# A change to a kernel

A Trainium2 kernel in Tile for eight cores. Each change is traced through the code before it is run; then its result is given, and at the end why.

## The inputs

From the reference program:

~~~python
kernel_name = 'mk_seq_preln_d1_jaxref_r4_206d28'
~~~

The reference program's inputs, by name, type and shape, before any split over the cores:

~~~text
L0_attn_x: bfloat16 [8, 1024, 256]
L0_attn_Wqkv: bfloat16 [256, 768]
L0_attn_Wo: bfloat16 [256, 256]
L0_attn_bo: bfloat16 [256]
L0_ffn_cn_w1: bfloat16 [256, 256]
L0_ffn_cn_b1: bfloat16 [256]
L0_ffn_cn_w2: bfloat16 [256, 128]
L0_ffn_cn_b2: bfloat16 [128]
L0_ffn_cn_w3: bfloat16 [128, 64]
L0_ffn_cn_b3: bfloat16 [64]
L0_ffn_cn_w4: bfloat16 [64, 1]
L0_ffn_cn_b4: bfloat16 [1]
L0_ffn_gc_w1: bfloat16 [256, 128]
L0_ffn_gc_b1: bfloat16 [128]
L0_ffn_gc_w2: bfloat16 [128, 64]
L0_ffn_gc_b2: bfloat16 [64]
L0_ffn_gc_w3: bfloat16 [64, 1]
L0_ffn_gc_b3: bfloat16 [1]
L0_ffn_adaptive_range: bfloat16 [1]
~~~

## The kernel

This version passes the check below.

~~~python
from contextlib import ExitStack
import ml_dtypes
import numpy as np
from concourse import bass, mybir
from concourse.libnrt import get_dma_mask_from_physical, logical_to_physical_core_id, PhysicalAddress
BF = mybir.dt.bfloat16
F32 = mybir.dt.float32
ACT = mybir.ActivationFunctionType
ALU = mybir.AluOpType
T, C, H, D = 1024, 256, 16, 16
G = 4
EPS = 1e-5
def input_shard_spec():
    return {"L0_attn_x": (("core_a", "core_b", "hbm"), None, None)}
def _constants():
    half = D // 2
    inv = 1.0 / 10000.0 ** (np.arange(half, dtype=np.float64) / half)
    ang = np.arange(T, dtype=np.float64)[None, :] * inv[:, None]
    cos = np.repeat(np.cos(ang), 2, axis=0)
    sin = np.repeat(np.sin(ang), 2, axis=0)
    sin[0::2] *= -1.0
    trig = np.tile(np.concatenate([cos, sin], axis=0), (4, 1))
    bf = ml_dtypes.bfloat16
    return trig.astype(bf), np.eye(128).astype(bf)
def kernel(tc, ins, outs):
    nc = tc.nc
    out = outs[0]
    trig_np, eye_np = _constants()
    trig_d = nc.inline_tensor(trig_np, name="c_trig")
    eye_d = nc.inline_tensor(eye_np, name="c_eye")
    I = {k.replace("L0_", ""): v for k, v in ins.items()}
    with (
        tc.sbuf_pool(name="const", bufs=1) as cp,
        tc.sbuf_pool(name="work", bufs=3) as wp,
        tc.psum_pool(name="ps", bufs=1) as pp,
        ExitStack() as stack,
    ):
        sp = stack.enter_context(tc.psum_pool(name="scores", bufs=3))
        nc.scalar.preload_act_table_set("natural_log_exp_and_others")
        xv = I["attn_x"][0].rearrange("(t p) c -> p t c", p=128)
        x = cp.tile([128, 8, C], BF, name="x")
        nc.sync.dma_start(out=x[:, 0:4, :], in_=xv[:, 0:4, :])
        wqkv = cp.tile([128, 2, 768], BF, name="wqkv")
        nc.scalar.dma_start(out=wqkv[:], in_=I["attn_Wqkv"][:, :].rearrange("(k p) n -> p k n", p=128))
        eye = cp.tile([128, 128], BF, name="eye")
        nc.sync.dma_start(out=eye[:], in_=eye_d[:, :])
        trig = cp.tile([128, T], BF, name="trig")
        nc.scalar.dma_start(out=trig[:], in_=trig_d[:, :])
        nc.sync.dma_start(out=x[:, 4:8, :], in_=xv[:, 4:8, :])
        def load(key, shape, view):
            t = cp.tile(shape, BF, name="w_" + key)
            nc.sync.dma_start(out=t[:], in_=view)
            return t
        wo = load("wo", [128, 2, C], I["attn_Wo"][:, :].rearrange("(k p) n -> p k n", p=128))
        w1 = load("w1", [128, 2, C], I["ffn_cn_w1"][:, :].rearrange("(k p) n -> p k n", p=128))
        w2 = load("w2", [128, 2, 128], I["ffn_cn_w2"][:, :].rearrange("(k p) n -> p k n", p=128))
        w3 = load("w3", [128, 64], I["ffn_cn_w3"][:, :])
        w4 = cp.tile([128, 2], BF, name="w4")
        nc.gpsimd.memset(w4[:], 0.0)
        b3 = cp.tile([128, 1], BF, name="b3")
        for j in range(2):
            nc.sync.dma_start(out=w4[64 * j : 64 * j + 64, j : j + 1], in_=I["ffn_cn_w4"][:, :])
            nc.sync.dma_start(
                out=b3[64 * j : 64 * j + 64, :], in_=I["ffn_cn_b3"][:].rearrange("(p o) -> p o", o=1)
            )
        b1 = load("b1", [128, 2], I["ffn_cn_b1"][:].rearrange("(k p) -> p k", p=128))
        b2 = load("b2", [128, 1], I["ffn_cn_b2"][:].rearrange("(p o) -> p o", o=1))
        b4 = load("b4", [128, 1], I["ffn_cn_b4"][:].partition_broadcast(128))
        g1 = load("g1", [128, 2, 128], I["ffn_gc_w1"][:, :].rearrange("(k p) n -> p k n", p=128))
        g2 = load("g2", [128, 64], I["ffn_gc_w2"][:, :])
        g3 = load("g3", [64, 1], I["ffn_gc_w3"][:, :])
        gb1 = load("gb1", [128, 1], I["ffn_gc_b1"][:].rearrange("(p o) -> p o", o=1))
        gb2 = load("gb2", [64, 1], I["ffn_gc_b2"][:].rearrange("(p o) -> p o", o=1))
        gb3 = load("gb3", [128, 1], I["ffn_gc_b3"][:].partition_broadcast(128))
        ar = load("ar", [128, 1], I["ffn_adaptive_range"][:].partition_broadcast(128))
        bo = load("bo", [128, C], I["attn_bo"][:].partition_broadcast(128))
        wq = cp.tile([128, 2, H, 32], BF, name="wq")
        wk = cp.tile([128, 2, H, 32], BF, name="wk")
        V = cp.tile([128, 8, H, 32], BF, name="V")
        xn = cp.tile([128, 8, C], BF, name="xn")
        xnT = cp.tile([128, 2, T], BF, name="xnT")
        Qa = cp.tile([128, G, T], BF, name="Qa")
        Ka = cp.tile([128, G, T], BF, name="Ka")
        Kr = cp.tile([128, G, T], BF, name="Kr")
        On = cp.tile([128, 8, C], BF, name="On")
        recs = cp.tile([128, 8, H], F32, name="recs")
        OT = cp.tile([128, 2, T], BF, name="OT")
        xb = cp.tile([128, 8, C], F32, name="xb")
        x1 = cp.tile([128, 8, C], F32, name="x1")
        x0 = cp.tile([128, 8, C], BF, name="x0")
        x0T = cp.tile([128, 2, T], BF, name="x0T")
        j0 = cp.tile([128, 8, C], BF, name="j0")
        n0 = cp.tile([128, 8, C], BF, name="n0")
        AB = cp.tile([128, 8, 2 * C], BF, name="AB")
        warm = cp.tile([128, 512], BF, name="warm")
        one = cp.tile([128, 1], BF, name="one")
        nc.gpsimd.memset(one[:], 1.0)
        ones = cp.tile([128, 1], BF, name="ones")
        nc.gpsimd.memset(ones[:], 1.0 / T)
        eps = cp.tile([128, 1], F32, name="eps")
        nc.gpsimd.memset(eps[:], EPS)
        tri = cp.tile([128, 2, 128], BF, name="tri")
        nc.gpsimd.memset(tri[:], 1.0)
        nc.gpsimd.affine_select(
            tri[:], tri[:], pattern=[[0, 2], [1, 128]], compare_op=ALU.is_ge, fill=0.0, base=0, channel_multiplier=-1
        )
        vcopy = nc.vector.tensor_copy
        def ln_stats(src, t0, n):
            mv = wp.tile([128, n, 2], F32, name="bnmv", bufs=3)
            for i in range(n):
                st = wp.tile([128, 6], F32, name="bnst", bufs=3)
                nc.vector.bn_stats(st[:], src[:, t0 + i, :])
                nc.vector.bn_aggr(mv[:, i, :], st[:])
            return mv
        def ln_apply(src, dst, t0, n, mv):
            r = wp.tile([128, n], F32, name="rstd", bufs=3)
            nc.scalar.activation(r[:], mv[:, :, 1], ACT.Ln, bias=eps[:])
            nc.scalar.activation(r[:], r[:], ACT.Exp, scale=-0.5)
            for i in range(n):
                nc.vector.tensor_scalar(
                    dst[:, t0 + i, :], src[:, t0 + i, :], mv[:, i, 0:1], r[:, i : i + 1], ALU.subtract, ALU.mult
                )
        misc_from = [(pp, "misc", 1)]
        I32 = mybir.dt.int32
        def ln_newton(src, dst, t0, n, mv, between={}):
            u = wp.tile([128, n], F32, name="nv", bufs=3)
            nc.vector.tensor_scalar(u[:], mv[:, :, 1], EPS, 0.5, ALU.add, ALU.mult)
            y = wp.tile([128, n], F32, name="ny", bufs=3)
            nc.vector.tensor_scalar(y[:].bitcast(I32), u[:].bitcast(I32), 1, None, ALU.logical_shift_right)
            nc.vector.tensor_scalar(y[:].bitcast(I32), y[:].bitcast(I32), -1, 0x5F3759DF - (1 << 22), ALU.mult, ALU.add)
            t = wp.tile([128, n], F32, name="nt", bufs=3)
            for it in range(2):
                nc.vector.tensor_tensor(t[:], y[:], y[:], ALU.mult)
                if it + 1 in between:
                    between[it + 1]()
                nc.vector.tensor_tensor(t[:], t[:], u[:], ALU.mult)
                nc.vector.scalar_tensor_tensor(y[:], t[:], 1.5, y[:], ALU.subtract, ALU.mult)
            for i in range(n):
                nc.vector.tensor_scalar(
                    dst[:, t0 + i, :], src[:, t0 + i, :], mv[:, i, 0:1], y[:, i : i + 1], ALU.subtract, ALU.mult
                )
        def misc(shape, dt, name):
            pool, tag, bufs = misc_from[0]
            return pool.tile(shape, dt, name=name, tag=tag, bufs=bufs)
        def transposes(src, dstT, t0, n, eng):
            ps = misc([128, 2, n, 128], BF, "tp")
            for i in range(n):
                for k in range(2):
                    nc.tensor.transpose(ps[:, k, i, :], src[:, t0 + i, k * 128 : (k + 1) * 128], eye[:])
            eng(dstT[:, :, t0 * 128 : (t0 + n) * 128], ps[:].rearrange("p k a b -> p k (a b)"))
        def project(w, dst, g, qt, ps):
            sl = slice(qt * 512, (qt + 1) * 512)
            for k in range(2):
                nc.tensor.matmul(
                    ps, w[:, k, 4 * g : 4 * g + 4, :].rearrange("p h d -> p (h d)"), xnT[:, k, sl],
                    start=(k == 0), stop=(k == 1),
                )
            nc.vector.tensor_tensor(dst[:, g, sl], ps, trig[:, sl], ALU.mult)
        swap = [i ^ 16 for i in range(32)]
        def rotate_k(g, c0, w):
            ks = wp.tile([128, 512], BF, name="ks", bufs=2)
            nc.vector.stream_shuffle(ks[:, 0:w], Ka[:, g, c0 : c0 + w], mask=swap)
            nc.vector.tensor_tensor(Kr[:, g, c0 : c0 + w], Ka[:, g, c0 : c0 + w], ks[:, 0:w], ALU.add)
        def project_k(g, qt, ps):
            project(wk, Ka, g, qt, ps)
            rotate_k(g, qt * 512, 512)
        def values(t, n, ps, eng):
            for j in range(n):
                for k in range(2):
                    nc.tensor.matmul(
                        ps[:, j, :], xnT[:, k, (t + j) * 128 : (t + j + 1) * 128], wqkv[:, k, 512:768],
                        start=(k == 0), stop=(k == 1),
                    )
            eng(V[:, t : t + n, :, 0:16], ps.rearrange("p j (h d) -> p j h d", d=16))
        def f_q(g, qt):
            return lambda: project(wq, Qa, g, qt, misc([128, 512], F32, "qp")[:])
        def f_k(g, qt):
            return lambda: project_k(g, qt, misc([128, 512], F32, "kp")[:])
        def f_v(t):
            return lambda: values(t, 2, misc([128, 2, C], F32, "vp")[:], vcopy)
        def units(qt):
            d = 4 * qt
            u = [[(kb, 0, 512, 0)] for kb in range(d)]
            return u + [[(d, 0, 512, 0)], [(d + 1, 128, 384, 0), (d + 3, 384, 128, 384)], [(d + 2, 256, 256, 0)]]
        order = [(0, 0), (1, 0), (0, 1), (1, 1), (2, 0), (3, 0), (2, 1), (3, 1)]
        steps = [(g, qt, u, i) for g, qt in order for i, u in enumerate(units(qt))]
        Ps, Os, osbs = {}, {}, {}
        def scores(s, pair):
            g, qt, unit, _ = steps[s]
            S = sp.tile([128, 2, 512], F32, name="S", tag="S", bufs=3)
            P = wp.tile([128, 2, 512], BF, name="P", bufs=8)
            Ps[s, pair] = P
            for kb, c0, w, off in unit:
                for j in range(2):
                    r = 32 * (2 * pair + j)
                    nc.tensor.matmul(
                        S[:, j, off : off + w],
                        Kr[r : r + 32, g, kb * 128 : (kb + 1) * 128],
                        Qa[r : r + 32, g, qt * 512 + c0 : qt * 512 + 512],
                        start=True, stop=True, skip_group_check=True,
                    )
            width = sum(u[2] for u in unit)
            nc.scalar.activation(P[:, :, 0:width], S[:, :, 0:width], ACT.Exp, scale=D**-0.5)
            for kb, c0, w, off in unit:
                if kb >= 4 * qt and s >= len(steps) - 2:
                    blk = P[:, :, off : off + 128]
                    nc.vector.tensor_tensor(blk, blk, tri[:], ALU.mult)
                elif kb >= 4 * qt:
                    blk = P[:, :, off : off + 128]
                    nc.gpsimd.affine_select(
                        blk, blk, pattern=[[0, 2], [1, 128]], compare_op=ALU.is_ge, fill=0.0,
                        base=0, channel_multiplier=-1,
                    )
        def weighted(s):
            g, qt, unit, i = steps[s]
            if i == 0:
                Os[g, qt] = pp.tile([128, 512], F32, name="O", tag="O", bufs=1)
            O = Os[g, qt]
            n = len(units(qt))
            for kb, c0, w, off in unit:
                for pair in range(2):
                    P = Ps[s, pair]
                    for j in range(2):
                        h = 2 * pair + j
                        nc.tensor.matmul(
                            O[32 * h : 32 * h + 32, c0:512], V[:, kb, 4 * g + h, :], P[:, j, off : off + w],
                            start=(i == 0), stop=(i == n - 1), skip_group_check=True,
                            tile_position=(0, 32 * h),
                        )
            return i == n - 1
        def normalize(g, t, osb, n):
            ps = misc([128, n, 4, 32], BF, "ot")
            for i in range(n):
                nc.tensor.transpose(
                    ps[:, i, :, :].rearrange("p h d -> p (h d)"), osb[:, i * 128 : (i + 1) * 128], eye[:]
                )
            rec = recs[:, t : t + n, 4 * g : 4 * g + 4].unsqueeze(3)
            nc.vector.reciprocal(rec, ps[:, :, :, 16:17])
            nc.vector.tensor_tensor(
                On[:, t : t + n, 64 * g : 64 * g + 64].rearrange("p t (h d) -> p t h d", d=16),
                ps[:, :, :, 0:16], rec.to_broadcast([128, n, 4, 16]), ALU.mult,
            )
        def flip(k, t, n, eng):
            ps = misc([128, n, 128], BF, "flip")
            for i in range(n):
                nc.tensor.transpose(ps[:, i, :], On[:, t + i, k * 128 : (k + 1) * 128], eye[:])
            eng(OT[:, k, t * 128 : (t + n) * 128], ps[:].rearrange("p a b -> p (a b)"))
        def finish_group(g, qt):
            osbs[g, qt] = wp.tile([128, 512], BF, name="osb", bufs=2)
            vcopy(osbs[g, qt][:], Os[g, qt][:])
        def out_proj(t, ks, dst):
            ps = misc([128, 2, C], F32, "yp")
            for j in range(2):
                for k in ks:
                    nc.tensor.matmul(
                        ps[:, j, :], OT[:, k, (t + j) * 128 : (t + j + 1) * 128], wo[:, k, :],
                        start=(k == ks[0]), stop=(k == ks[-1]),
                    )
            nc.vector.tensor_tensor(dst[:, t : t + 2, :], ps[:], xb[:, t : t + 2, :], ALU.add)
        def twist(t):
            q = [x0[:, t : t + 2, 64 * m : 64 * m + 64] for m in range(4)]
            z = [j0[:, t : t + 2, 64 * m : 64 * m + 64] for m in range(4)]
            nc.gpsimd.tensor_copy(z[0], q[2])
            nc.gpsimd.tensor_scalar(z[1], q[3], -1.0, None, ALU.mult)
            nc.gpsimd.tensor_scalar(z[2], q[0], -1.0, None, ALU.mult)
            nc.gpsimd.tensor_copy(z[3], q[1])
            nc.vector.tensor_scalar(n0[:, t : t + 2, :], x0[:, t : t + 2, :], -1.0, None, ALU.mult)
        def f_ab(t, eng):
            def go():
                ps = misc([128, 2 * C], F32, "abp")
                for k in range(2):
                    nc.tensor.matmul(
                        ps[:], x0T[:, k, t * 128 : (t + 1) * 128], wAB[:, k, :], start=(k == 0), stop=(k == 1)
                    )
                eng(AB[:, t, :], ps[:])
            return go
        gparts = [cp.tile([128, 2], F32, name=f"gs{i}") for i in range(2)]
        th0 = cp.tile([128, 4], F32, name="th0")
        def gsum(t0):
            ps = misc([128, 2], F32, "gm")
            for t in range(t0, t0 + 4):
                for k in range(2):
                    nc.tensor.matmul(
                        ps[:, k : k + 1], x0[:, t, k * 128 : (k + 1) * 128], ones[:],
                        start=(t == t0 and k == 0), stop=(t == t0 + 3), skip_group_check=True,
                    )
            nc.vector.tensor_copy(gparts[t0 // 4][:], ps[:])
        mvs = {}
        def first_half():
            def stats(t):
                out_proj(t, [0, 1], x1)
                mvs[t] = ln_stats(x1, t, 2)
            def apply(t):
                ln_apply(x1, x0, t, 2, mvs[t])
                twist(t)
            return stats, apply
        for dst, off, copy in ((wk, 256, nc.gpsimd.tensor_copy), (wq, 0, nc.gpsimd.tensor_copy)):
            src = wqkv[:, :, off : off + 256]
            for k in range(2):
                copy(dst[:, k, :, 0:16], src[:, k, :].rearrange("p (h d) -> p h d", d=16))
                s5 = src[:, k, :].rearrange("p (h i two) -> p h i two", i=8, two=2)
                d5 = dst[:, k, :, 16:32].rearrange("p h (i two) -> p h i two", two=2)
                copy(d5[:, :, :, 0], s5[:, :, :, 1])
                copy(d5[:, :, :, 1], s5[:, :, :, 0])
        nc.gpsimd.memset(V[:, :, :, 16:32], 1.0)
        def s_half():
            return sp.tile([128, 2, 512], F32, name="kq0", tag="S", bufs=3)[:, 0, :]
        def rstd(mv, n):
            r = wp.tile([128, n], F32, name="rstd", bufs=3)
            nc.scalar.activation(r[:], mv[:, :, 1], ACT.Ln, bias=eps[:])
            nc.scalar.activation(r[:], r[:], ACT.Exp, scale=-0.5)
            return r
        def shift(mv, r, n):
            nb = wp.tile([128, n], F32, name="nmean", bufs=3)
            nc.vector.scalar_tensor_tensor(nb[:], mv[:, :, 0], -1.0, r[:], ALU.mult, ALU.mult)
            return nb
        def apply_act(t, nb, r, i):
            nc.scalar.activation(
                xn[:, t, :], x[:, t, :], ACT.Identity, bias=nb[:, i : i + 1], scale=r[:, i : i + 1]
            )
        def apply_dve(t, mv, r, i):
            nc.vector.tensor_scalar(
                xn[:, t, :], x[:, t, :], mv[:, i, 0:1], r[:, i : i + 1], ALU.subtract, ALU.mult
            )
        def stats_into(mv, i, t):
            st = wp.tile([128, 6], F32, name="bnst", bufs=3)
            nc.vector.bn_stats(st[:], x[:, t, :])
            nc.vector.bn_aggr(mv[:, i, :], st[:])
        def flip_xn(t, n, dsts):
            for i in range(n):
                for k in range(2):
                    nc.tensor.transpose(dsts[k][:, i * 128 : (i + 1) * 128], xn[:, t + i, k * 128 : (k + 1) * 128], eye[:])
        def s_bf(name):
            return sp.tile([128, 2, 512], BF, name=name, tag="S", bufs=3)
        def start():
            nc.vector.memset(warm[:], 0.0)
            wps = misc([128, 512], F32, "warmp")
            for _ in range(11):
                nc.tensor.matmul(wps[:], warm[:, 0:128], warm[:], start=True, stop=True)
            mv = [wp.tile([128, 2, 2], F32, name=f"mv{i}", bufs=1) for i in range(4)]
            stats_into(mv[0], 0, 0)
            stats_into(mv[0], 1, 1)
            r0 = rstd(mv[0], 2)
            stats_into(mv[1], 0, 2)
            nb0 = shift(mv[0], r0, 2)
            stats_into(mv[1], 1, 3)
            apply_act(0, nb0, r0, 0)
            r1 = rstd(mv[1], 2)
            apply_act(1, nb0, r0, 1)
            for i in range(2):
                apply_dve(2 + i, mv[1], r1, i)
            ta, tb = misc([128, 512], BF, "tp0"), s_bf("tp1")[:, 0, :]
            flip_xn(0, 4, (ta, tb))
            stats_into(mv[2], 0, 4)
            nc.scalar.copy(xnT[:, 0, 0:512], ta[:])
            vcopy(xnT[:, 1, 0:512], tb)
            stats_into(mv[2], 1, 5)
            r2 = rstd(mv[2], 2)
            kp, qp = s_half(), s_half()
            for w, p in ((wk, kp), (wq, qp)):
                for k in range(2):
                    nc.tensor.matmul(
                        p, w[:, k, 0:4, :].rearrange("p h d -> p (h d)"), xnT[:, k, 0:512], start=(k == 0), stop=(k == 1)
                    )
            nc.vector.tensor_tensor(Ka[:, 0, 0:128], kp[:, 0:128], trig[:, 0:128], ALU.mult)
            rotate_k(0, 0, 128)
            nb2 = shift(mv[2], r2, 2)
            nc.vector.tensor_tensor(Qa[:, 0, 0:512], qp, trig[:, 0:512], ALU.mult)
            for i in range(2):
                apply_act(4 + i, nb2, r2, i)
            nc.vector.tensor_tensor(Ka[:, 0, 128:512], kp[:, 128:512], trig[:, 128:512], ALU.mult)
            scores(0, 0)
            scores(0, 1)
            rotate_k(0, 128, 384)
            project(wq, Qa, 1, 0, pp.tile([128, 512], F32, name="q10", tag="O", bufs=1)[:])
            project_k(1, 0, misc([128, 512], F32, "k10")[:])
            scores(1, 0)
            scores(1, 1)
            for i in range(2):
                stats_into(mv[3], i, 6 + i)
            scores(2, 0)
            values(0, 2, pp.tile([128, 2, C], F32, name="v0", tag="O", bufs=1)[:], vcopy)
            scores(2, 1)
            r3 = rstd(mv[3], 2)
            values(2, 2, misc([128, 2, C], F32, "v2")[:], vcopy)
            scores(3, 0)
            scores(3, 1)
            for i in range(2):
                apply_dve(6 + i, mv[3], r3, i)
        sgn = cp.tile([128, 1], F32, name="sgn")
        nc.gpsimd.memset(sgn[0:64, :], 1.0)
        nc.gpsimd.memset(sgn[64:128, :], -1.0)
        wAB = cp.tile([128, 2, 2 * C], BF, name="wAB")
        for k in range(2):
            nc.gpsimd.tensor_copy(wAB[:, k, 0:C], w1[:, k, :])
        nc.gpsimd.tensor_scalar(wAB[:, 0, C:], w1[:, 1, :], sgn[:], -1.0, ALU.mult, ALU.mult)
        nc.gpsimd.tensor_scalar(wAB[:, 1, C:], w1[:, 0, :], sgn[:], None, ALU.mult)
        g3r = cp.tile([64, 128], BF, name="g3r")
        nc.gpsimd.tensor_copy(g3r[:], g3[:].to_broadcast([64, 128]))
        b4h = cp.tile([128, 1], F32, name="b4h")
        nc.gpsimd.tensor_scalar(b4h[:], b4[:], 0.5, None, ALU.mult)
        gb3h = cp.tile([128, 1], F32, name="gb3h")
        nc.gpsimd.tensor_scalar(gb3h[:], gb3[:], 0.5, None, ALU.mult)
        c3 = cp.tile([128, 1], F32, name="c3")
        nc.gpsimd.tensor_scalar(c3[:], ar[:], 0.3, None, ALU.mult)
        c7 = cp.tile([128, 1], F32, name="c7")
        nc.gpsimd.tensor_scalar(c7[:], ar[:], 0.7, None, ALU.mult)
        mine = cp.tile([128, 8, C], BF, name="mine")
        cA = cp.tile([128, 1], F32, name="cA")
        def global_net():
            gm = wp.tile([128, 2], BF, name="gmean")
            nc.vector.tensor_tensor(gm[:], gparts[0][:], gparts[1][:], ALU.add)
            yield "PE", 0.05, 0.0
            ps = misc([128, 1], F32, "gh1")
            for k in range(2):
                nc.tensor.matmul(ps[:], g1[:, k, :], gm[:, k : k + 1], start=(k == 0), stop=(k == 1))
            yield "ACT", 0.15, 0.0
            gh1 = wp.tile([128, 1], BF, name="gh1s")
            nc.scalar.activation(gh1[:], ps[:], ACT.Gelu, bias=gb1[:])
            yield "PE", 0.03, 0.0
            ps = misc([64, 1], F32, "gh2")
            nc.tensor.matmul(ps[:], g2[:], gh1[:], start=True, stop=True)
            yield "ACT", 0.15, 0.0
            gh2 = wp.tile([64, 1], BF, name="gh2s")
            nc.scalar.activation(gh2[:], ps[:], ACT.Gelu, bias=gb2[:])
            yield "PE", 0.03, 0.0
            ps = misc([128, 1], F32, "gh3")
            nc.tensor.matmul(ps[:], g3r[:], gh2[:], start=True, stop=True)
            yield "ACT", 0.15, 0.0
            thg = wp.tile([128, 1], F32, name="thg")
            nc.scalar.activation(thg[:], ps[:], ACT.Tanh, bias=gb3h[:], scale=0.5)
            yield "DVE", 0.15, 0.0
            nc.vector.tensor_scalar(cA[:], thg[:], c7[:], 0.1, ALU.mult, ALU.add)
        chunks = [(0, 2), (2, 2), (4, 2), (6, 2), (0, 4)]
        def net(c, cyc):
            t0, n = chunks[c]
            w, half = 128 * n, 64 * n
            h1 = wp.tile([128, 2, 512], BF, name="h1", bufs=4)
            p1 = 0.19 * n
            yield "PE", 2 * p1, 0.16 * n if cyc else 0.0
            h1p = []
            for m in range(2):
                ps = fp.tile([128, 512], F32, name="h1p", tag="f", bufs=6)
                h1p.append(ps)
                if cyc == 0:
                    for k in range(2):
                        nc.tensor.matmul(
                            ps[:, 0:w], w1[:, k, m * 128 : (m + 1) * 128], x0T[:, k, t0 * 128 : t0 * 128 + w],
                            start=(k == 0), stop=(k == 1),
                        )
                else:
                    for i in range(n):
                        for q, d in enumerate(state[c, "diag"][i]):
                            nc.tensor.matmul(
                                ps[:, i * 128 : (i + 1) * 128],
                                AB[:, t0 + i, q * C + m * 128 : q * C + (m + 1) * 128], d,
                                start=(q == 0), stop=(q == 1), skip_group_check=True,
                            )
            yield "ACT", 0.3 + 0.22 * n, p1
            for m in range(2):
                nc.scalar.activation(h1[:, m, 0:w], h1p[m][:, 0:w], ACT.Gelu, bias=b1[:, m : m + 1])
            yield "PE", 0.19 * n, 0.09 * n
            ps = fp.tile([128, 512], F32, name="h2p", tag="f", bufs=6)
            for k in range(2):
                nc.tensor.matmul(ps[:, 0:w], w2[:, k, :], h1[:, k, 0:w], start=(k == 0), stop=(k == 1))
            yield "ACT", 0.15 + 0.11 * n, 0.0
            h2 = wp.tile([128, 512], BF, name="h2", bufs=4)
            nc.scalar.activation(h2[:, 0:w], ps[:, 0:w], ACT.Gelu, bias=b2[:])
            yield "PE", 0.1 * n, 0.0
            ps = fp.tile([128, 260], F32, name="h3p", tag="f", bufs=6)
            for j in range(2):
                nc.tensor.matmul(
                    ps[64 * j : 64 * j + 64, 0:half], w3[:], h2[:, j * half : (j + 1) * half], start=True, stop=True,
                    skip_group_check=True, tile_position=(0, 64 * j),
                )
            yield "ACT", 0.15 + 0.055 * n, 0.0
            h3 = wp.tile([128, 256], BF, name="h3", bufs=4)
            nc.scalar.activation(h3[:, 0:half], ps[:, 0:half], ACT.Gelu, bias=b3[:])
            yield "PE", 0.05, 0.0
            for i in range(n // 2):
                nc.tensor.matmul(
                    ps[:, 256 + i : 256 + n : n // 2], h3[:, i * 128 : (i + 1) * 128], w4[:], start=True, stop=True,
                    skip_group_check=True,
                )
            yield "ACT", 0.15, 0.0
            th = th0 if c == 4 else wp.tile([128, n], F32, name=f"th{n}", bufs=4)
            nc.scalar.activation(th[:], ps[:, 256 : 256 + n], ACT.Tanh, bias=b4h[:], scale=0.5)
            state[c, "th"] = th[:]
        def update(c, cyc):
            t0, n = chunks[c]
            def small(name):
                return wp.tile([128, n], F32, name=f"{name}{n}", bufs=4)
            cn = small("cn")
            nc.vector.tensor_scalar(cn[:], state[c, "th"], c3[:], cA[:], ALU.mult, ALU.add)
            if cyc == 2:
                for i in range(n):
                    base, js = state[c, "pre"][i]
                    nc.vector.scalar_tensor_tensor(
                        mine[:, t0 + i, :], js, cn[:, i : i + 1], base, ALU.mult, ALU.add
                    )
                return
            if cyc == 0:
                state[c, "c1"] = cn
                vs = (None, cn)
            else:
                c1 = state[c, "c1"]
                a, b, t = small("a"), small("b"), small("t")
                nc.vector.tensor_tensor(t[:], cn[:], c1[:], ALU.mult)
                nc.vector.tensor_tensor(b[:], cn[:], c1[:], ALU.add)
                nc.vector.tensor_scalar(a[:], t[:], -1.0, 1.0, ALU.mult, ALU.add)
                vs = state[c, "ab"] = (a, b)
            ds = []
            for i in range(n):
                dd = []
                for v in vs:
                    if v is None:
                        dd.append(eye[:])
                        continue
                    d = wp.tile([128, 128], BF, name="diag", bufs=16)
                    nc.vector.tensor_scalar(d[:], eye[:], v[:, i : i + 1], None, ALU.mult)
                    dd.append(d[:])
                ds.append(dd)
            state[c, "diag"] = ds
        def prefinal(c):
            t0, n = chunks[c]
            state[c, "pre"] = []
            for i in range(0, n, 2):
                yield "PE", 0.75, 0.0
                js = pp.tile([128, 2, C], F32, name="js", tag=("O", "misc")[c % 2], bufs=1)
                s2 = fp.tile([128, 2, C], F32, name="s2", tag="f", bufs=6)
                for dst, u, v in ((s2, x0, j0), (js, j0, n0)):
                    if dst is js:
                        yield "PE", 0.75, 0.2
                    for j in range(2):
                        da, db = state[c, "diag"][i + j]
                        nc.tensor.matmul(
                            dst[:, j, :], da, u[:, t0 + i + j, :], start=True, stop=False, skip_group_check=True
                        )
                        nc.tensor.matmul(
                            dst[:, j, :], db, v[:, t0 + i + j, :], start=False, stop=True, skip_group_check=True
                        )
                yield "DVE", 0.6, 0.9
                base = wp.tile([128, 2, C], F32, name="base", bufs=4)
                nc.vector.tensor_tensor(base[:], s2[:], x1[:, t0 + i : t0 + i + 2, :], ALU.add)
                state[c, "pre"] += [(base[:, j, :], js[:, j, :]) for j in range(2)]
        bad = cp.tile([1, 1], mybir.dt.int32, name="bad")
        DEN_MIN, DEN_MAX = 1e-20, 1e25
        low = cp.tile([128, 8 * H], F32, name="low")
        good = cp.tile([128, 8 * H], BF, name="good")
        def check_ranges():
            r = recs[:].rearrange("p t h -> p (t h)")
            return (
                lambda: nc.vector.tensor_scalar(low[:], r, 1.0 / DEN_MIN, None, ALU.is_le),
                lambda: nc.vector.scalar_tensor_tensor(good[:], r, 1.0 / DEN_MAX, low[:], ALU.is_ge, ALU.mult),
            )
        def count_bad():
            ps = misc([1, 8 * H], F32, "goods")
            nc.tensor.matmul(ps[:], one[:], good[:], start=True, stop=True)
            total = wp.tile([1, 1], F32, name="total", bufs=1)
            nc.vector.reduce_sum(total[:], ps[:], axis=mybir.AxisListType.X)
            nc.vector.tensor_scalar(bad[:], total[:], -1.0, float(128 * 8 * H), ALU.mult, ALU.add)
        def exact_softmax():
            span = 896 + T
            spare = AB[:].rearrange("p t c -> p (t c)")
            after = spare[:, 2048 : 2048 + span]
            before = j0[:].rearrange("p t c -> p (t c)")[:, 0:span]
            for m, base, step, cm in ((after, 896, -1, 1), (before, -896, 1, -1)):
                nc.gpsimd.memset(m, 0.0)
                nc.gpsimd.affine_select(
                    m, m, pattern=[[step, span]], compare_op=ALU.is_ge, fill=-1e30, base=base, channel_multiplier=cm
                )
            zero = wp.tile([128, 128], BF, name="zero", bufs=1)
            nc.gpsimd.memset(zero[:], 0.0)
            pick = spare[:, 0:2048].rearrange("p (h m) -> p h m", h=H)
            vcopy(pick, eye[:, 0:H].unsqueeze(2).to_broadcast([128, H, 128]))
            maxT = n0[:].rearrange("p t c -> p (t c)")[:, 0:T]
            rows = wp.tile([128, 4], F32, name="rows", bufs=1)
            nc.gpsimd.memset(rows[:], 0.0)
            for j in range(4):
                nc.gpsimd.memset(rows[32 * j : 32 * j + 32, j : j + 1], 1.0)
            ds = bass.ds
            with tc.For_i(0, 8, hint_engines=()) as t:
                top = wp.tile([128, 2, H], F32, name="top", bufs=2)
                with tc.For_i(0, G, hint_engines=()) as g:
                    for j in range(4):
                        qz = wp.tile([128, 128], BF, name="qz", bufs=4)
                        nc.vector.tensor_scalar(
                            qz[:], Qa[:, ds(g, 1), ds(t * 128, 128)].squeeze(1), rows[:, j : j + 1], None, ALU.mult
                        )
                        for half in range(2):
                            hs = slice(half * 512, half * 512 + 512)
                            ps = misc([128, 512], F32, "rowmax")
                            nc.tensor.matmul(ps[:], qz[:], Kr[:, ds(g, 1), hs].squeeze(1), start=True, stop=True)
                            nc.vector.tensor_tensor(
                                ps[:], ps[:], after[:, ds(896 + half * 512 - t * 128, 512)], ALU.add
                            )
                            nc.vector.reduce_max(
                                top[:, half : half + 1, ds(4 * g + j, 1)].squeeze(1), ps[:], axis=mybir.AxisListType.X
                            )
                neg = wp.tile([128, 128], BF, name="neg", bufs=2)
                nc.vector.memset(neg[:], 0.0)
                nc.vector.tensor_tensor(top[:, 0, :], top[:, 0, :], top[:, 1, :], ALU.max)
                nc.vector.tensor_scalar(neg[:, 0:H], top[:, 0, :], -1.0, None, ALU.mult)
                ps = misc([128, 128], BF, "maxp")
                nc.tensor.transpose(ps[:], neg[:], eye[:])
                vcopy(maxT[:, ds(t * 128, 128)], ps[:])
            O = [pp.tile([128, 512], F32, name="Ox", tag=tag, bufs=1) for tag in ("O", "misc")]
            with tc.For_i(0, G, hint_engines=()) as g:
                for qt in range(2):
                    nc.tensor.matmul(
                        O[qt][:], zero[:], trig[:, 0:512], start=True, stop=False, skip_group_check=True
                    )
                with tc.For_i(0, 8, hint_engines=()) as kb:
                    vb = wp.tile([128, 4, 32], BF, name="vb", bufs=2)
                    vcopy(vb[:], V[:, ds(kb, 1), ds(4 * g, 4), :].squeeze(1))
                    kz = wp.tile([128, 4, 128], BF, name="kz", bufs=2)
                    for j in range(4):
                        nc.vector.tensor_scalar(
                            kz[:, j, :], Kr[:, ds(g, 1), ds(kb * 128, 128)].squeeze(1), rows[:, j : j + 1], None, ALU.mult
                        )
                    for qt in range(2):
                        qs = slice(qt * 512, qt * 512 + 512)
                        for h in range(4):
                            r = 32 * h
                            ps = misc([128, 512], F32, "Sx")
                            nc.tensor.matmul(
                                ps[:], kz[:, h, :], Qa[:, ds(g, 1), qs].squeeze(1),
                                start=True, stop=False, skip_group_check=True,
                            )
                            nc.tensor.matmul(
                                ps[:], pick[:, ds(4 * g + h, 1), :].squeeze(1), maxT[:, qs], start=False, stop=True,
                                skip_group_check=True,
                            )
                            nc.vector.tensor_tensor(
                                ps[:], ps[:], before[:, ds(896 + qt * 512 - kb * 128, 512)], ALU.add
                            )
                            P = wp.tile([128, 512], BF, name="Px", bufs=4)
                            nc.scalar.activation(P[:], ps[:], ACT.Exp, scale=D**-0.5)
                            nc.tensor.matmul(
                                O[qt][r : r + 32, :], vb[:, h, :], P[:],
                                start=False, stop=False, skip_group_check=True, tile_position=(0, r),
                            )
                for qt in range(2):
                    osb = wp.tile([128, 512], BF, name="osb", bufs=2)
                    vcopy(osb[:], O[qt][:])
                    ps = misc([128, 4, 4, 32], BF, "ot")
                    for i in range(4):
                        nc.tensor.transpose(
                            ps[:, i, :, :].rearrange("p h d -> p (h d)"), osb[:, i * 128 : (i + 1) * 128], eye[:]
                        )
                    rec = wp.tile([128, 4, 4, 1], F32, name="recx", bufs=2)
                    nc.vector.reciprocal(rec[:], ps[:, :, :, 16:17])
                    nc.vector.tensor_tensor(
                        On[:, 4 * qt : 4 * qt + 4, ds(64 * g, 64)].rearrange("p t (h d) -> p t h d", d=16),
                        ps[:, :, :, 0:16], rec[:].to_broadcast([128, 4, 4, 16]), ALU.mult,
                    )
            for t in range(8):
                nc.vector.tensor_tensor(xb[:, t, :], x[:, t, :], bo[:], ALU.add)
            sums = wp.tile([128, 8, 2], F32, name="sums", bufs=1)
            with tc.For_i(0, 8, hint_engines=()) as t:
                on = wp.tile([128, C], BF, name="onx", bufs=1)
                vcopy(on[:], On[:, ds(t, 1), :].squeeze(1))
                ot = wp.tile([128, 2, 128], BF, name="otx", bufs=1)
                ps = misc([128, 2, 128], BF, "flip")
                for k in range(2):
                    nc.tensor.transpose(ps[:, k, :], on[:, k * 128 : (k + 1) * 128], eye[:])
                vcopy(ot[:], ps[:])
                ps = misc([128, C], F32, "yp")
                for k in range(2):
                    nc.tensor.matmul(ps[:], ot[:, k, :], wo[:, k, :], start=(k == 0), stop=(k == 1))
                xx = wp.tile([128, 1, C], F32, name="xx", bufs=1)
                nc.vector.tensor_tensor(xx[:], ps[:].unsqueeze(1), xb[:, ds(t, 1), :], ALU.add)
                vcopy(x1[:, ds(t, 1), :], xx[:])
                xt = wp.tile([128, 1, C], BF, name="xt", bufs=1)
                ln_newton(xx, xt, 0, 1, ln_stats(xx, 0, 1))
                vcopy(x0[:, ds(t, 1), :], xt[:])
                ps = misc([128, 2, 128], BF, "tp")
                gm = misc([128, 2], F32, "gm")
                for k in range(2):
                    xk = xt[:, 0, k * 128 : (k + 1) * 128]
                    nc.tensor.transpose(ps[:, k, :], xk, eye[:])
                    nc.tensor.matmul(gm[:, k : k + 1], xk, ones[:], start=True, stop=True, skip_group_check=True)
                vcopy(x0T[:, :, ds(t * 128, 128)], ps[:])
                vcopy(sums[:, ds(t, 1), :].squeeze(1), gm[:])
            for j in range(2):
                nc.vector.reduce_sum(
                    gparts[j][:], sums[:, 4 * j : 4 * j + 4, :].rearrange("p t k -> p k t"), axis=mybir.AxisListType.X
                )
            for t in (0, 2, 4, 6):
                twist(t)
            with tc.For_i(0, 4, hint_engines=()) as t:
                ps = misc([128, 2 * C], F32, "abp")
                for k in range(2):
                    nc.tensor.matmul(
                        ps[:], x0T[:, k, ds(t * 128, 128)], wAB[:, k, :], start=(k == 0), stop=(k == 1)
                    )
                vcopy(AB[:, ds(t, 1), :].squeeze(1), ps[:])
            for _ in net(4, 0):
                pass
        post_stats, post_apply = first_half()
        def f_norm(g, qt):
            return lambda: normalize(g, 4 * qt, osbs[g, qt], 4)
        def f_flip(k, qt):
            return lambda: flip(k, 4 * qt, 4, vcopy)
        def f_part(t):
            return lambda: out_proj(t, [0], xb)
        def f_stats(t):
            return lambda: post_stats(t)
        def f_apply(t):
            return lambda: post_apply(t)
        plan = {
            2: [lambda: transposes(xn, xnT, 4, 4, vcopy)], 3: [f_q(0, 1)], 4: [f_norm(0, 0)], 5: [f_k(0, 1)], 6: [f_v(4)],
            7: [f_norm(1, 0)], 8: [f_v(6)], 9: [f_q(1, 1)], 10: [f_q(2, 0)], 11: [f_k(1, 1)], 12: [f_q(3, 0)],
            14: [f_norm(0, 1)], 15: [f_k(2, 0)], 16: [f_k(3, 0)], 17: [f_k(2, 1)], 18: [f_flip(0, 0)], 19: [f_q(2, 1)],
            21: [f_norm(1, 1)], 22: [f_q(3, 1)],
            23: [f_flip(0, 1)], 24: [f_norm(2, 0)], 25: [f_part(4)], 26: [f_part(6)], 27: [f_norm(3, 0)],
            28: [f_k(3, 1)], 29: [f_flip(1, 0)], 30: [f_stats(0)], 31: [f_stats(2)], 32: [f_apply(0), f_apply(2)],
            34: [f_norm(2, 1)], 35: [lambda: transposes(x0, x0T, 0, 4, vcopy)], 36: [lambda: gsum(0)],
        }
        N = len(steps)
        ET = mybir.EngineType
        sent = [(0, 2), (2, 2), (4, 2), (6, 2)]
        every = [cp.tile([128, 8, n, C], BF, name=f"every{k}") for k, (_, n) in enumerate(sent)]
        comm = ExitStack()
        cc = comm.enter_context(
            tc.collective(replica_groups=[list(range(8))], shared_outs=[e[:] for e in every], sems=4)
        )
        with tc.manual_schedule(engines={ET.PE, ET.Activation, ET.DVE, ET.Pool}):
            start()
            for s in range(N + 1):
                if 3 < s + 1 < N:
                    scores(s + 1, 0)
                    scores(s + 1, 1)
                if s >= 1:
                    g, qt, unit, _ = steps[s - 1]
                    if weighted(s - 1) and (g, qt) != (G - 1, 1):
                        finish_group(g, qt)
                if 16 <= s < 24:
                    t = s - 16
                    nc.gpsimd.tensor_tensor(xb[:, t, :], x[:, t, :], bo[:], ALU.add)
                for f in plan.get(s, ()):
                    f()
            stack.close()
            fp = stack.enter_context(tc.psum_pool(name="ffn", bufs=6, reuse_waits="tile"))
            misc_from[0] = (fp, "f", 6)
            nc.scalar.preload_act_table_set("gelu_and_others")
            state = {}
            thread = net(4, 0)
            for _ in range(3):
                next(thread)
            g, qt = G - 1, 1
            osb = wp.tile([128, 512], BF, name="osb", bufs=2)
            for c0 in (0, 256):
                vcopy(osb[:, c0 : c0 + 256], Os[g, qt][:, c0 : c0 + 256])
            for t in (4, 6):
                normalize(g, t, osb[:, (t - 4) * 128 : (t - 2) * 128], 2)
            for t in (4, 6):
                flip(1, t, 2, vcopy)
            for t in (4, 6):
                ps = misc([128, 2, C], F32, "yp")
                for j in range(2):
                    nc.tensor.matmul(
                        ps[:, j, :], OT[:, 1, (t + j) * 128 : (t + j + 1) * 128], wo[:, 1, :], start=True, stop=True
                    )
                for j in range(2):
                    nc.vector.tensor_tensor(x1[:, t + j, :], ps[:, j, :], xb[:, t + j, :], ALU.add)
            for _ in range(4):
                next(thread)
            mv = ln_stats(x1, 4, 4)
            marks = check_ranges()
            ln_newton(x1, x0, 4, 4, mv, dict(zip((1, 2), marks)))
            for _ in thread:
                pass
            for t in range(4):
                f_ab(t, nc.scalar.copy)()
            count_bad()
            gsum(4)
            for t in (4, 6):
                transposes(x0, x0T, t, 2, nc.scalar.copy)
        for t in (4, 6):
            twist(t)
        with tc.If(nc.values_load(bad[0:1, 0:1], min_val=0, max_val=128 * 8 * H) != 0):
            exact_softmax()
        HOP = 0.2
        threads, free = {}, {"PE": 0.0, "ACT": 0.0, "DVE": 0.0}
        def spawn(name, gen, at, bias):
            part = next(gen, None)
            if part:
                threads[name] = [at, gen, part, bias]
        def drain(name):
            if name in threads:
                for _ in threads.pop(name)[1]:
                    pass
        def f_abs(c):
            t0, n = chunks[c]
            for t in range(t0, t0 + n):
                yield "PE", 0.5, 0.0
                ps = misc([128, 2 * C], F32, "abp")
                for k in range(2):
                    nc.tensor.matmul(
                        ps[:], x0T[:, k, t * 128 : (t + 1) * 128], wAB[:, k, :], start=(k == 0), stop=(k == 1)
                    )
                yield "DVE", 0.6, 0.0
                vcopy(AB[:, t, :], ps[:])
        now = [0.0]
        def life(c, first):
            n = chunks[c][1]
            for cyc in range(first, 3):
                if cyc == 1:
                    drain(("ab", c))
                for k, part in enumerate(net(c, cyc)):
                    if k == 1 and cyc == 0:
                        spawn(("ab", c), f_abs(c), now[0], 0.1)
                    if k == (2 if c < 2 else 4) and cyc == 2:
                        spawn(("pre", c), prefinal(c), now[0], 0.3)
                    yield part
                yield "DVE", 0.3 + (0.35 + 0.33 * n if cyc == 1 else 0.163 * n if cyc == 0 else 0.4 * n), 0.0
                if cyc == 2:
                    drain(("pre", c))
                update(c, cyc)
        def common():
            yield from global_net()
            spawn(1, first_half_life(1), now[0], 0.15)
            yield from first_half_life(0)
        def first_half_life(c):
            state[c, "th"] = th0[:, 2 * c : 2 * c + 2]
            yield "DVE", 0.65, 0.0
            update(c, 0)
            yield from life(c, 1)
        with tc.manual_schedule(engines={ET.PE, ET.Activation, ET.DVE}):
            spawn(0, common(), 0.0, 0.0)
            spawn(2, life(2, 0), 0.0, 0.3)
            spawn(3, life(3, 0), 0.0, 0.4)
            while threads:
                def start_of(name):
                    at, _, (engine, _, lead), bias = threads[name]
                    return max(at + HOP - lead, free[engine])
                name = min(threads, key=lambda k: start_of(k) + threads[k][3])
                at, gen, (engine, cost, lead), bias = threads[name]
                begin = start_of(name)
                end = max(begin + cost, at + HOP + 0.1)
                free[engine] = begin + cost
                now[0] = end
                part = next(gen, None)
                if part is None:
                    threads.pop(name, None)
                else:
                    threads[name][0], threads[name][2] = end, part
        def route(arm, rank):
            first = arm.logical - arm.logical % 8
            node = arm.node_id_4 & 1
            src = logical_to_physical_core_id(first + rank, node, trn_type="TRN2")
            dst = logical_to_physical_core_id(first, node, trn_type="TRN2")
            return PhysicalAddress.from_phys(dst), get_dma_mask_from_physical(src, dst)
        for arm in tc.SwitchCoreId([ET.Pool, ET.SP], n=512):
            rank = arm.logical % 8
            pa, mask = route(arm, rank)
            for k, (t0, n) in enumerate(sent):
                cc.remote_dma(
                    every[k][:, rank, :, :], mine[:, t0 : t0 + n, :], remote_sem=cc.sems[k], pid=pa.pnc,
                    routing_id=pa.rid, dma_engine_mask=mask,
                )
            if rank == 0:
                total = sum(bin(route(arm, r)[1]).count("1") for r in range(8))
                for k, (t0, n) in enumerate(sent):
                    nc.sync.dma_start(
                        out=out[0].rearrange("(t p) c -> p t c", p=128)[:, t0 : t0 + n, :], in_=mine[:, t0 : t0 + n, :]
                    )
                    cc.wait_inc(cc.sems[k], total, acquire=[every[k][:]])
                    for r in range(1, 8):
                        nc.sync.dma_start(
                            out=out[r].rearrange("(t p) c -> p t c", p=128)[:, t0 : t0 + n, :],
                            in_=every[k][:, r, :, :],
                        )
        comm.close()
~~~

## The check

Each version is built for the chip and then run in the instruction-level simulator with its race detector on. The run must end, and the outputs must be finite and agree with the reference within bounds. A version can fail by a data race, a semaphore race, a deadlock, NaN or inf, wrong values, a read of memory that it has not written, or a refusal by the build. The simulator fills memory that was never written with NaN and refuses most reads of bytes that still belong to an earlier tile. Tile gives a tile its slot at its first write; tiles of one tag take their slots in the order in which the code first writes them, while other ready work may be reordered; a deadlock over slots is found when the kernel is built.

## Change 1, to the kernel above

~~~diff
--- before.py
+++ after.py
@@ -92,7 +92,7 @@
         j0 = cp.tile([128, 8, C], BF, name="j0")
         n0 = cp.tile([128, 8, C], BF, name="n0")
         AB = cp.tile([128, 8, 2 * C], BF, name="AB")
-        warm = cp.tile([128, 512], BF, name="warm")
+        warm = AB[:, 0, :]
         one = cp.tile([128, 1], BF, name="one")
         nc.gpsimd.memset(one[:], 1.0)
         ones = cp.tile([128, 1], BF, name="ones")
@@ -333,10 +333,10 @@
         def s_bf(name):
             return sp.tile([128, 2, 512], BF, name=name, tag="S", bufs=3)
         def start():
-            nc.vector.memset(warm[:], 0.0)
+            nc.vector.memset(warm, 0.0)
             wps = misc([128, 512], F32, "warmp")
             for _ in range(11):
-                nc.tensor.matmul(wps[:], warm[:, 0:128], warm[:], start=True, stop=True)
+                nc.tensor.matmul(wps[:], warm[:, 0:128], warm, start=True, stop=True)
             mv = [wp.tile([128, 2, 2], F32, name=f"mv{i}", bufs=1) for i in range(4)]
             stats_into(mv[0], 0, 0)
             stats_into(mv[0], 1, 1)
@@ -431,7 +431,7 @@
             nc.scalar.activation(thg[:], ps[:], ACT.Tanh, bias=gb3h[:], scale=0.5)
             yield "DVE", 0.15, 0.0
             nc.vector.tensor_scalar(cA[:], thg[:], c7[:], 0.1, ALU.mult, ALU.add)
-        chunks = [(0, 2), (2, 2), (4, 2), (6, 2), (0, 4)]
+        chunks = [(0, 2), (2, 2), (4, 2), (6, 2), (0, 4), (4, 4)]
         def net(c, cyc):
             t0, n = chunks[c]
             w, half = 128 * n, 64 * n
@@ -483,13 +483,13 @@
                     skip_group_check=True,
                 )
             yield "ACT", 0.15, 0.0
-            th = th0 if c == 4 else wp.tile([128, n], F32, name=f"th{n}", bufs=4)
+            th = th0 if c == 4 else wp.tile([128, n], F32, name=f"th{n}", bufs=8)
             nc.scalar.activation(th[:], ps[:, 256 : 256 + n], ACT.Tanh, bias=b4h[:], scale=0.5)
             state[c, "th"] = th[:]
         def update(c, cyc):
             t0, n = chunks[c]
             def small(name):
-                return wp.tile([128, n], F32, name=f"{name}{n}", bufs=4)
+                return wp.tile([128, n], F32, name=f"{name}{n}", bufs=8)
             cn = small("cn")
             nc.vector.tensor_scalar(cn[:], state[c, "th"], c3[:], cA[:], ALU.mult, ALU.add)
             if cyc == 2:
@@ -516,7 +516,7 @@
                     if v is None:
                         dd.append(eye[:])
                         continue
-                    d = wp.tile([128, 128], BF, name="diag", bufs=16)
+                    d = wp.tile([128, 128], BF, name="diag", bufs=24)
                     nc.vector.tensor_scalar(d[:], eye[:], v[:, i : i + 1], None, ALU.mult)
                     dd.append(d[:])
                 ds.append(dd)
@@ -540,7 +540,7 @@
                             dst[:, j, :], db, v[:, t0 + i + j, :], start=False, stop=True, skip_group_check=True
                         )
                 yield "DVE", 0.6, 0.9
-                base = wp.tile([128, 2, C], F32, name="base", bufs=4)
+                base = wp.tile([128, 2, C], F32, name="base", bufs=3)
                 nc.vector.tensor_tensor(base[:], s2[:], x1[:, t0 + i : t0 + i + 2, :], ALU.add)
                 state[c, "pre"] += [(base[:, j, :], js[:, j, :]) for j in range(2)]
         bad = cp.tile([1, 1], mybir.dt.int32, name="bad")
@@ -809,8 +809,6 @@
                 if cyc == 1:
                     drain(("ab", c))
                 for k, part in enumerate(net(c, cyc)):
-                    if k == 1 and cyc == 0:
-                        spawn(("ab", c), f_abs(c), now[0], 0.1)
                     if k == (2 if c < 2 else 4) and cyc == 2:
                         spawn(("pre", c), prefinal(c), now[0], 0.3)
                     yield part
@@ -820,17 +818,27 @@
                 update(c, cyc)
         def common():
             yield from global_net()
-            spawn(1, first_half_life(1), now[0], 0.15)
-            yield from first_half_life(0)
-        def first_half_life(c):
-            state[c, "th"] = th0[:, 2 * c : 2 * c + 2]
+            threads.pop("global", None)
+            spawn(1, half_life(1), now[0], 0.3)
+            spawn(0, half_life(0), now[0], 0.1)
+        def pair():
+            for k, part in enumerate(net(5, 0)):
+                if k == 1:
+                    for c in (2, 3):
+                        spawn(("ab", c), f_abs(c), now[0], 0.1)
+                yield part
+            spawn(3, half_life(3), now[0], 0.1)
+            threads.pop(2, None)
+            spawn(2, half_life(2), now[0], 0.0)
+        def half_life(c):
+            drain("global")
+            state[c, "th"] = (th0 if c < 2 else state[5, "th"])[:, 2 * (c % 2) : 2 * (c % 2) + 2]
             yield "DVE", 0.65, 0.0
             update(c, 0)
             yield from life(c, 1)
         with tc.manual_schedule(engines={ET.PE, ET.Activation, ET.DVE}):
-            spawn(0, common(), 0.0, 0.0)
-            spawn(2, life(2, 0), 0.0, 0.3)
-            spawn(3, life(3, 0), 0.0, 0.4)
+            spawn("global", common(), 0.0, 0.0)
+            spawn(2, pair(), 0.0, 0)
             while threads:
                 def start_of(name):
                     at, _, (engine, _, lead), bias = threads[name]
@@ -843,7 +851,8 @@
                 now[0] = end
                 part = next(gen, None)
                 if part is None:
-                    threads.pop(name, None)
+                    if name in threads and threads[name][1] is gen:
+                        threads.pop(name)
                 else:
                     threads[name][0], threads[name][2] = end, part
         def route(arm, rank):
~~~

### Trace

**Step 1. Hunks in order.**
- `warm = AB[:, 0, :]` replaces a [128, 512] bf16 const tile. The memset and the eleven warm-up matmuls use that view.
- `chunks` gains index 5, `(4, 4)`.
- `th{n}` and the `small` tags go from 4 to 8 slots, `diag` from 16 to 24, `base` from 4 to 3.
- `life` no longer spawns `f_abs`.
- `common`, `pair` and `half_life` replace the old second-half start. `pair` runs cycle 0 of tiles 4 to 7 as one width-512 net, then spawns chunks 3 and 2.
- The loop pops a finished thread only if its entry still holds that generator.

**Step 2. Does `warm` keep legal operands and order?** AB is [128, 8, 512], so `AB[:, 0, :]` is [128, 512] bf16 and `warm[:, 0:128]` is [128, 128]. `nc.vector.memset(warm, 0.0)` writes those bytes before the matmuls read them. The next writer is `f_ab(0)` through `nc.scalar.copy`. It writes the same tile AB, so the tracked write-after-read orders it behind the matmuls. `exact_softmax` writes `spare` later, by the same tracking.

**Step 3. Space.** `warm` frees 1024 bytes per partition, `diag` adds 8 x 256 = 2048, `base` frees 2 x 256 x 4 = 2048. Tags `th2`, `cn2`, `a2`, `b2`, `t2` add four slots each, and `th4` is new with eight: 28 tiny slots. At 32 bytes each that is 896, so the net is -128. The rounding of tiny tiles and the kernel's total are not on the page. Growth is near nil.

**Step 4. Net 5 shapes.** n = 4 gives w = 512, half = 256. `h1` is [128, 2, 512] and each `h1p` is 512 fp32, one bank. `h3p` uses columns 0 to 255, then 256 to 259 of 260. For i = 0, 1 the slice `256 + i : 260 : 2` takes columns {256, 258} and {257, 259}. Column 256 + 2j + i therefore holds token tile 4 + 2j + i. `half_life(2)` takes columns 0:2 (tiles 4, 5), and `half_life(3)` takes 2:4 (tiles 6, 7). The values land where `update` expects them.

**Step 5. Is anything read before it is written?** `update` reads `cA`, written at the end of `global_net`. `half_life` begins with `drain("global")`. If global is unfinished, the generator is exhausted there, which also spawns 1 and 0. If common itself spawns them, it has popped "global" first, so a running generator is never re-entered. `state[5, "th"]` is set before the `for` in `pair` ends, ahead of its spawns. AB rows 4 to 7 come from `f_abs(2)` and `f_abs(3)`, which `life(c, 1)` drains at `cyc == 1`. Rows 0 to 3 were written by `f_ab`. At the end of `pair`, `threads[2][1] is gen` is false, so the new thread 2 survives.

**Step 6. Emission order, first trips.** Global takes PE at 0.2, pair PE at 0.25 to 1.77. At 1.77 both `ab` threads spawn. They and global interleave with pair. Global finishes on DVE at 4.71 and spawns 1 and 0. Thread 0 runs `update(0, 0)` at 5.31. Pair ends at 5.88 and spawns 3 and 2. `ab3` finishes at 6.56. Then come `update(2, 0)` from 6.56, `update(3, 0)` from 7.21 and `update(1, 0)` from 7.86.

**Step 7. Middle trips.** `update(0, 1)` starts at 11.18, `update(2, 1)` at 12.49, `update(3, 1)` at 14.04. Thread 1 lags through its bias of 0.3. `pre0` spawns at 13.69, `pre2` at 15.97, `pre3` at 17.69.

**Step 8. Do three `base` slots and single `js` slots deadlock?** Four `base` tiles are made in all. The danger is a fourth base, or a second `js` of one tag, written in code before the update that frees an earlier one. At 17.49 `pre0` emits only its `s2`. Its `js` object exists, but a slot is taken at first write. At 18.04 thread 2 reaches its update: `drain(("pre", c))` emits `s2`, `js` (tag "O") and the first base, and `update(2, 2)` reads both at once. At 18.44 `pre0` writes its `js` in "O", after that update. At 19.14 thread 0 drains its base and runs `update(0, 2)`. Thread 3 follows with `js` in "misc", base and its update near 20.24, with bias 0.1 against thread 1's 0.3. Only then does thread 1 run `update(1, 1)`, so its `pre` spawns later, in a free "misc". At most two bases overlap.

**Step 9. Do the six "f" banks run out?** Counting tiles written whose last read is not yet emitted: 3 after net 5's first stage, 3 with `gh3` and two `abp`, and 4 after `h1p` of thread 1 at 10.45. It is again 4 at 12.37, 13.68, 15.40 and 16.74. The count stays below six, so no PE write waits on a read placed behind it. With "O" and "misc" the banks total eight.

**Step 10. Other slots.** `diag` holds two per chunk after cycle 0 and four after cycle 1, so at most 16 plus a few against 24. `h1`, `h2`, `h3` have four slots for at most four live threads. Each `h1` is written on ACT just before its `h2p` matmuls. `cn2` makes 12 tiles; `c1` of each chunk dies in `update(c, 1)`, and eight slots cover that.

**Step 11. Races.** No semaphore line changes. `mine` is still written four times by `update(c, 2)`, ahead of the `remote_dma` calls that read it, and the chunk tiles in `sent` are unchanged. Two engines on one bank stay ordered by Tile's tracking.

**Step 12. Weighing.** The riskiest change is `base` at three slots with the reshuffled threads. It is closed by `drain(("pre", c))` standing directly before `update(c, cyc)`, plus the stagger of step 8. What remains is hand-timed ties and the unseen space total. The forecast is that the version passes.

Verdict before the run: it passes the check (chance of passing: 86 in 100).

### Result

The version passed the check.

## Why change 1 passed

A near version deadlocked:

~~~text
concourse.bass_interp.DeadlockException: Deadlock detected!
Tile cn2_1894 (needed by I-1895, InstTensorScalarPtr from kernel.py::494) is waiting for a slot of tag 'cn2' (without tag= or offset=, a tile's tag is its name) of pool 'work' (bufs=4); all of that tag's slots are held by cn2_1796, cn2_1814, cn2_1833, cn2_1845.
If the tiles on a line above must be live at the same time, raise bufs= for their tag or give some of them another tag.
Core 0, ins I-1899, InstTensorTensor from kernel.py::508 deadlocked waiting for instruction I-1895, InstTensorScalarPtr from kernel.py::494 to complete in instruction I-1899
[cut]
~~~

From that version to this one (the hunks that bear on the fault; 9 others are left out):

~~~diff
--- before.py
+++ after.py
@@ -490,5 +490,5 @@
             t0, n = chunks[c]
             def small(name):
-                return wp.tile([128, n], F32, name=f"{name}{n}", bufs=4)
+                return wp.tile([128, n], F32, name=f"{name}{n}", bufs=8)
             cn = small("cn")
             nc.vector.tensor_scalar(cn[:], state[c, "th"], c3[:], cA[:], ALU.mult, ALU.add)
~~~

The place most likely to break is the `cn2` tag. `update` creates `cn` on each of three cycles for each of four chunks, 12 tiles in all. The cycle-0 tile is kept by `state[c, "c1"] = cn` and is last read in `update(c, 1)`, at `nc.vector.tensor_tensor(t[:], cn[:], c1[:], ALU.mult)` and the `b` add. Both come after that update has written a new `cn`.

With all four chunks past cycle 0 before any reaches `update(c, 1)`, four `c1` tiles are live and the next `cn` needs a fifth slot. The trace's own times give that order here. The near version had `bufs=4`. Its message names a `cn2` tile waiting while four others hold the slots, and an `InstTensorTensor` (I-1899) waiting for that tile's writer, I-1895. Only a cycle-0 `cn` is read outside its own `update`, so the four holders are the four `c1`. Counted from the printed hunk, line 494 writes `cn` and line 508 is the `t` multiply, which reads both the new `cn` and a `c1`: the slot frees only after reads that need the blocked write.

`return wp.tile([128, n], F32, name=f"{name}{n}", bufs=8)` gives eight slots against a need of five. The rule comes from the message and from the stated rule that a tile takes its slot at first write.

The base kernel, with four slots, was likely protected by its stagger: not all four `c1` were live when the first cycle-1 `cn` was written.

On a chip. No chip run of this version is shown, and a pass in the simulator leaves that open.

The trace in hindsight. The forecast was right. Step 10 decided it: "eight slots cover that". It did not count the need, though steps 6 and 7 supply it: `update(0, 0)`, `update(2, 0)`, `update(3, 0)` and `update(1, 0)` all precede `update(0, 1)`, so four `c1` plus one new `cn` make five. Step 12 named `base` as the riskiest change, while the near run failed on `cn2`. Step 8's count of four `base` tiles against three slots is sound, since each chunk makes one. The pass settles the open doubts about the unformed space total of step 3, the hand-timed order of steps 6 to 8 and the bank count of step 9, for the build and simulator.

To carry over. When a change reorders threads so that more chunks run in step, count for each tag the tiles kept from an earlier cycle plus the one being written before their last read, and compare that with `bufs`.
